# A change to a kernel

A Trainium2 kernel in raw Bass. Each change is traced through the code before it is run; then its result is given, and at the end why.

## The inputs

The reference program's inputs, by name, type and shape:

~~~text
x: float32 [2, 2048, 512]
ctx_1024: float32 [2, 128, 512]
L0_xattn_Wq: float32 [512, 512]
L0_xattn_bq: float32 [512]
L0_xattn_Wk: float32 [512, 512]
L0_xattn_bk: float32 [512]
L0_xattn_Wv: float32 [512, 512]
L0_xattn_bv: float32 [512]
L0_xattn_Wo: float32 [512, 512]
L0_xattn_bo: float32 [512]
L0_ffn_router_w: float32 [16, 512]
L0_ffn_correction_bias: float32 [16]
L0_ffn_gate_w: float32 [16, 512, 128]
L0_ffn_up_w: float32 [16, 512, 128]
L0_ffn_down_w: float32 [16, 128, 512]
L0_ffn_shared_gate_w: float32 [1024, 512]
L0_ffn_shared_up_w: float32 [1024, 512]
L0_ffn_shared_down_w: float32 [512, 1024]
~~~

## The kernel

This version passes the check below. Parts that the changes do not touch are left out, as marked.

~~~python
from contextlib import ExitStack
import numpy as np
import concourse.bass as bass
from concourse import mybir
F32 = mybir.dt.float32
F16 = mybir.dt.float16
ALU = mybir.AluOpType
ACT = mybir.ActivationFunctionType
AX_X = mybir.AxisListType.X
P = 128
B, L, D = 2, 2048, 512
M = 128
TOP_K = int(2 * np.log(L))
E, H = 16, 128
GROUPS, PER_GROUP, TOP_GROUPS, TOP_E = 4, 4, 2, 4
HS = 1024
SH = HS // H
KC = D // P
S = B * L
T = S // P
TB = 4
NB = S // (P * TB)
BLK = P * TB
NA = L // P
PTW = M + L + M
EARLY = L - BLK
STEPS = (((0, L // 2), (L // 2, EARLY)), ((0, EARLY),))
EPS = 1e-5
WS = 64.0
NP = S * TOP_E
BLOCKS = (NP + E * (P - 1)) // P
COLUMNS = BLOCKS + BLOCKS % 2
UNROLLED = 8
LOOPED = BLOCKS // UNROLLED - 1
WITH = 2
FIRST = 5
SPLIT = E // (FIRST - WITH)
HALF = NB // B
ORDER = (0, 2, 1, 3)
TURN_AT = (0, 2, 1, 3)
CW = 16
ATTEND = {1: 2, 3: 3, 5: 4, 7: 5, 9: 6, 11: 7}
NORM = {0: 1, **{g + 2: n for g, n in ATTEND.items()}}
THIRD_AHEAD = (3, 5)
ROUTE = {2: 1, **{g + 4: n for g, n in ATTEND.items()}}
CONVERT = {15: 1, **{g: 1 for g in range(17, 24)}, **{g: 1 for g in (25, 26, 28, 29, 31, 32, 35, 37)}}
PLACES = 22
HOT = {26: (0, 3), 27: (3, 6), 28: (6, 9), 29: (9, 11), 30: (11, 14), 31: (14, 17), 32: (17, 19), 33: (19, 22), 34: (22, 25),
       35: (25, 27), 36: (27, 30), 37: (30, 32)}
LAST = range(FIRST * SH, S // BLK * SH)
OLD = (6, 7, 7)
OUT_AT, IN_AT, QUARTER_AT = (10, 16, 22, 28), (36, 42, 48, 54), (60, 68, 76, 84)
OLD_IN = {-1: (0, 1), 0: (2, 3), 1: (4, 5), 2: (6, 7), 7: (8, 9), 9: (10, 11), 11: (12, 13), 12: (14, 15), 16: (16, 17), 18: (18, 19)}
X1_IN = {4: (24, 25), 5: (26, 27), 13: (28, 29), 14: (30, 31)}
TURN_IN = (3, 6, 8, 10)
PARTS_AT = (0, 4, *(6,) * 6, 4, *(6,) * 4, 4, 6, 6, 4, *(6,) * 6, 4)
RING = 4
SUM_AT = {(0, 0, 10): 1, (0, 0, 11): 2, **{(0, 1, n): i + 3 for i, n in enumerate((0, 1, 3, 4, 6, 7, 9, 10))},
          (1, 0, 11): 0, **{(1, 1, n): n + 11 for n in range(NA - 11)}}
WEIGHTS = {1: (3, 4), 2: (5,), 4: (6,), 5: (7,)}
WARM = 4
ID_MID = S / 2.0
ROUND = 12582912.0
GONE = -3.0e38
C_ID, C_ONES, C_J0, C_J1, C_IS, C_T = 0, 128, 132, 260, 388, 516
C_END = C_T + NA * P
R_EXP, R_BLK, R_TRI = 0, E, E + COLUMNS
R_END = R_TRI + P
def constants():
    c = np.zeros((P, C_END), np.float32)
    eye = np.eye(P, dtype=np.float32)
    c[:, C_ID:C_ID + P] = eye
    c[:, C_ONES:C_ONES + 4] = [1, 1, 1, -1]
    c[0, C_J0] = 1
    c[:, C_J1:C_J1 + P][1:, 1:] = eye[1:, 1:][::-1]
    scale = 1.0 / (4 * D)
    c[:, C_IS:C_IS + P] = eye * scale
    d = np.arange(L)
    hilbert = np.zeros(L)
    hilbert[1::2] = -2.0 / L / np.tan(np.pi * d[1::2] / L)
    q, p = np.arange(P)[:, None], np.arange(P)[None, :]
    for a in range(NA):
        c[:, C_T + a * P:C_T + (a + 1) * P] = scale * hilbert[(P * a + p - q) % L]
    r = np.zeros((P, R_END), np.float32)
    r[:, R_EXP:R_EXP + E] = np.arange(E)
    r[:, R_BLK:R_BLK + COLUMNS] = np.arange(COLUMNS)
    r[:, R_TRI:R_TRI + P] = q < p
    return c, r
class Links:
    def __init__(self, engine, semaphore):
        self.engine, self.semaphore, self.count = engine, semaphore, 0
    def start(self, instruction):
        self.count += 1
        instruction.then_inc(self.semaphore, 1)
    def wait(self):
        self.engine.wait_ge(self.semaphore, self.count)
    def done(self, instruction):
        self.start(instruction)
        self.wait()
def build(nc, x, ctxT, wk, wqT, wv, wo, biases, bo, cb, routerT, gu_w, dn_w, const, const_r, out):
    with ExitStack() as ctx:
        def sem(name):
            return ctx.enter_context(nc.semaphore(name))
        KB = 1024
        R1, R2, R3 = 48 * KB, 96 * KB, 65280
        arena = ctx.enter_context(nc.sbuf_tensor("arena", [P, (R1 + R2 + R3) // 4], F32))
        def view(offset, shape, dt=F32):
            n = int(np.prod(shape))
            v = arena[:, offset // 4:(offset + n * (2 if dt == F16 else 4)) // 4]
            if dt != F32:
                v = v.bitcast(dt)
            if len(shape) == 2:
                v = v.rearrange("p (a b) -> p a b", a=shape[0])
            elif len(shape) == 3:
                v = v.rearrange("p (a b c) -> p a b c", a=shape[0], b=shape[1])
            return v
        wk_sb, wq_sb = view(0, [KC, D]), view(8 * KB, [KC, D])
        wv_sb, wo_sb = view(16 * KB, [KC, D]), view(24 * KB, [KC, D])
        ctx_sb = view(32 * KB, [KC, B * M])
        kT, vT = view(36 * KB, [KC, B * M]), view(40 * KB, [KC, B * M])
        xn_b0 = view(0, [TB, D])
        gu_hi_s, gu_lo_s = view(0, [SH, 2 * D], F16), view(16 * KB, [SH, 2 * D], F16)
        dn_hi_s, dn_lo_s = view(32 * KB, [SH, D], F16), view(40 * KB, [SH, D], F16)
        o = R1
        x_sb = view(o, [T, D])
        xnT = [view(o + 64 * KB, [KC, BLK]), view(o + 72 * KB, [KC, BLK])]
        skew_c = [view(o + 80 * KB, [L]), view(o + 88 * KB, [L])]
        skew_d = [view(o + 88 * KB, [L]), view(24 * KB, [L])]
        xtb_c = view(o + 80 * KB, [2, 2 * KC, BLK], F16)
        gu_hi_r, gu_lo_r = view(o, [E, 2 * D], F16), view(o + 32 * KB, [E, 2 * D], F16)
        dn_hi_r, dn_lo_r = view(o + 64 * KB, [E, D], F16), view(o + 80 * KB, [E, D], F16)
        o1 = R1 + R2
        vo = view(o1 + 10368, [B, 2, D], F16)
        st = [view(o1 + 14464, [2, BLK], F16), view(o1 + 16512, [2, BLK], F16)]
        s_silu, s_h = view(o1, [BLK]), view(o1 + 2 * KB, [BLK])
        s_hb = view(o1 + 4 * KB, [2, 2, BLK], F16)
        zeros = view(o1, [BLK])
        scores = view(o1 + 8 * KB, [T * E])
        xtb_p = arena[:, (o1 + 10368) // 4:(o1 + 10368 + 32 * KB) // 4].bitcast(F16).rearrange(
            "p (j r) -> p j r", j=2)[:, :, 0:2 * KC * BLK].rearrange("p j (n q) -> p j n q", n=2 * KC)
        o2 = o1 + 18560
        pt = [view(o2, [PTW]), view(o1, [PTW])]
        c_sb, c_t = view(o2 + 9216, [C_T]), view(o2 + 16 * KB, [NA * P])
        hi16 = [view(o2, [TB, D], F16), view(o2 + 32 * KB, [TB, D], F16)]
        lo16 = [view(o2 + 4 * KB, [TB, D], F16), view(o + 76 * KB, [TB, D], F16)]
        biased, tmp, cnt, slot = (view(o2 + 2 * KB * i, [T * E]) for i in range(4))
        before_tile, so_far_b = view(o2, [(T + 1) * E], F16), view(o2 + 6 * KB, [T * E], F16)
        so_far = before_tile[:, E:]
# ... lines 149 to 164 left out
        top8_e = view(o + 91 * KB, [T, 8])
        picked = [view(o + 92 * KB + KB * i, [T * E], F16) for i in range(TOP_E)]
        hot_row = [view(o2 + KB * i, [TOP_E, P], F16) for i in range(4)]
        hot_blk = [view(o2 + 4 * KB + 2 * COLUMNS * TOP_E * i, [TOP_E, COLUMNS], F16) for i in range(3)]
        hot_blk.append(view(o1 + 8 * KB, [TOP_E, COLUMNS], F16))
        xgT = view(o3, [2, 2 * KC, P], F16)
        xd = [xg[:, 3, :], view(o1 + 4 * KB, [2 * D], F16)]
# ... lines 172 to 174 left out
        r_hb, r_hT = view(o3 + 10 * KB, [2, 2, H], F16), view(o3 + 11 * KB, [2, 2, P], F16)
        ybuf = [view(o + 8 * KB * r, [TOP_E, D]) for r in range(RING)]
        old = [view(o + 8 * KB * (RING + k), [TB, D]) for k in range(FIRST)]
        xt_end = view(o + 88 * KB, [2 * KC, BLK], F16)
        x1_end = {FIRST: x1b, **{k: view(o + 8 * KB * (RING + k - 1), [TB, D]) for k in range(FIRST + 1, NB)}}
        o4 = o3 + 12 * KB
        small = view(o4, [(R1 + R2 + R3 - o4) // 4])
        at = [0]
        def little(n, dt=F32):
            words = n if dt != F16 else (n + 1) // 2
            v = small[:, at[0]:at[0] + words]
            at[0] += words
            assert at[0] <= (R1 + R2 + R3 - o4) // 4
            return v if dt == F32 else v.bitcast(dt)
# ... lines 189 to 223 left out
        weights16 = little(2 * P, F16).rearrange("p (v n) -> p v n", v=2)
        places16 = little(COLUMNS, F16)
        token_id = little(T)
        token_now = little(8, I32)
        load_e, nblk, first_a, first_b, last_blk = (early[:, E * i:E * i + E] for i in range(5))
        bank = [ctx.enter_context(nc.psum_tensor(f"bank{i}", [P, 512], F32)) for i in range(8)]
        bank16 = [bk[:, :].bitcast(F16) for bk in bank]
        pt_dram = nc.dram_tensor("pt_dram", [B, P, PTW], F32)
        g_dram = nc.dram_tensor("g_dram", [B, 2, M + L], F16)
        xr_dram = nc.dram_tensor("xr_dram", [S, 2 * D], F16)
        x1_dram = nc.dram_tensor("x1_dram", [S, D], F32)
        x1s_dram = nc.dram_tensor("x1s_dram", [FIRST, P, TB, D], F32)
        y_dram = nc.dram_tensor("y_dram", [BLOCKS * P, D], F32)
        x_rows = x.rearrange("(q t p) d -> q p t d", t=TB, p=P)
        xr_rows = xr_dram.rearrange("(q t p) d -> q p t d", t=TB, p=P)
        x1_rows = x1_dram.rearrange("(q t p) d -> q p t d", t=TB, p=P)
        out_rows = out.rearrange("(q t p) d -> q p t d", t=TB, p=P)
        out_tiles = out.rearrange("(t p) d -> t p d", p=P)
        y_tiles = y_dram.rearrange("(n p) d -> n p d", p=P)
        def only(v, i, *rest):
            v = v[(slice(None), bass.ds(i, 1)) + rest]
            names = "abcd"[:len(v.shape) - 1]
            if len(v.shape) == 3:
                return v.rearrange("p a b -> p (a b)")
            return v.rearrange("p a b c -> p (a b) c")
        def item(d, i):
            d = d[bass.ds(i, 1)]
            if len(d.shape) == 3:
                return d.rearrange("a p n -> (a p) n")
            return d.rearrange("a p t n -> (a p) t n")
        def skewed(b, start, pitch, first, end):
            return bass.AP(pt_dram, b * P * PTW + start + first, [[pitch, P], [1, end - first]])
        s_const, s_tables, s_kw2 = sem("identity_in"), sem("tables_in"), sem("wk_in_2")
        s_kw, s_qw, s_vw, s_ow = (sem(n) for n in ("wk_in", "wq_in", "wv_in", "wo_in"))
        s_x = [sem(f"x_in{q}") for q in range(NB)]
        s_misc = sem("router_in")
        s_mm, s_mm_sb = sem("projection_done"), sem("projection_saved")
        s_var, s_std, s_xn = sem("var_ready"), sem("std_ready"), sem("xn_ready")
        s_nmr, s_xna = sem("shift_ready"), sem("xn_ready_by_act")
        s_tp, s_tp_sb = sem("transposed"), sem("transposes_saved")
        s_pt, s_pt_sb = sem("pt_done"), sem("pt_saved")
        s_ptw = [sem(f"pt_written{b}") for b in range(B)]
        s_pte = sem("pt_early_written")
        s_sk, s_sk2 = ([sem(f"skew_{part}_in{b}") for b in range(B)] for part in ("early", "late"))
        s_u, s_u_sb = sem("sums_done"), sem("sums_saved")
        s_ev, s_ev_sb = sem("even_done"), sem("even_saved")
        s_mT, s_mT_sb = sem("mean_done"), sem("mean_saved")
        s_cand, s_cand_in = sem("candidates_ready"), sem("candidates_in")
        s_best, s_exp = sem("best_ready"), sem("exp_done")
        s_list, s_list_in, s_tile_exp = sem("chosen_ready_by_tile"), sem("chosen_in_by_tile"), sem("tile_exp_done")
        s_total, s_inv = sem("total_spread"), sem("total_inverted")
        s_g, s_gw = sem("g_ready"), sem("g_written")
        s_xbo, s_warm, s_vo = sem("x_plus_bo"), sem("zeros_ready"), sem("vo_low_ready")
        s_st = [sem("circulant_in0"), sem("circulant_in1")]
        s_at, s_x1, s_bn = sem("attention_done"), sem("x1_ready"), sem("bn_stats_done")
        s_mv, s_rstd = sem("moments_ready"), sem("rstd_ready")
        s_xn0, s_hi0, s_lo0 = sem("block0_xn2_ready"), sem("block0_hi_ready"), sem("block0_lo_ready")
        s_var2, s_std2, s_xn2 = sem("var2_ready"), sem("std2_ready"), sem("xn2_ready")
        s_hi, s_lo = sem("xn2_hi_ready"), sem("xn2_lo_ready")
        s_tp2 = sem("xn2_turned")
        s_lg, s_lgs, s_lgl = sem("logits_done"), sem("logits_saved"), sem("low_logits_saved")
        s_x1w = sem("x1_written")
        s_xrw = [sem("xr_written0"), sem("xr_written1")]
        s_stage = [sem(f"stage_in{i}") for i in range(4)]
        s_stage_r = [sem("routed_stage_in0"), sem("routed_stage_in1")]
        s_whi, s_wlo = sem("shared_w_hi"), sem("shared_w_lo")
        s_wrd_r = sem("routed_w_read")
        s_whi_r, s_wlo_r = sem("routed_w_hi"), sem("routed_w_lo")
        s_rt = sem("router_split")
        s_sig, s_chosen, s_rank = sem("scores_ready"), sem("chosen_ready"), sem("ranks_done")
        s_sofar = sem("chosen_so_far_ready")
        s_expert, s_picked = sem("block_experts_ready"), sem("picked_used")
        s_hot, s_hot_used, s_tok = sem("one_hot_ready"), sem("one_hot_used"), sem("tokens_ready")
        s_token_now = sem("tokens_copied")
        s_ids = sem("token_ids_ready")
        s_dve = sem("dve_step")
        s_xt, s_x1i = sem("xt_in"), sem("x1_in")
        s_r0, s_r0a, s_r0d = sem("rows0_turned"), sem("rows0_saved_by_act"), sem("rows0_saved_by_dve")
        s_xq = {k: sem(f"xt_quarters_in{k}") for k in (FIRST + 1, FIRST + 2)}
        s_sg, s_su, s_ss, s_sh32 = sem("shared_gate"), sem("shared_up"), sem("shared_silu"), sem("shared_h32")
        s_shh, s_shl, s_sd = sem("shared_h_hi"), sem("shared_h_lo"), sem("shared_down")
        s_x1s, s_x1sw = sem("x1s_ready"), sem("x1s_written")
        s_xg = [sem(f"rows_gathered{r}") for r in range(3)]
        s_xd, s_dt = ([sem(f"fourth_rows_{n}{h}") for h in range(2)] for n in ("gathered", "turned"))
        s_tx, s_txe = sem("rows_turned"), sem("turned_rows_saved")
        s_rg, s_rs, s_rh = sem("routed_gate_up"), sem("routed_silu"), sem("routed_h32")
        s_ht, s_hte = sem("routed_h_turned"), sem("routed_h_turned_saved")
        s_rhh, s_rhl = sem("routed_h_hi"), sem("routed_h_lo")
        s_rd, s_ye = sem("routed_down"), sem("y_saved")
        s_yw = [sem(f"y_written{r}") for r in range(4)]
        s_yg = [sem(f"y_gathered{r}") for r in range(RING)]
        s_old = [sem(f"x1s_in{k}") for k in range(FIRST)]
        s_x1e = [sem(f"x1_in_late{k}") for k in range(NB - FIRST - 1)]
        s_ylast = [sem(f"last_y_gathered{e}") for e in range(TOP_E)]
        s_cmb = sem("result_added")
        s_fin = sem("last_down_done")
        s_out = sem("out_written")
        turns = []
        for k, olds in enumerate(OLD):
            turns += [(FIRST + k, (FIRST + k) * TB + t) for t in range(TB)]
            turns += [(FIRST + k, m) for m in range(sum(OLD[:k]), sum(OLD[:k + 1]))]
        of_block = [[n for n, (k, m) in enumerate(turns) if k == FIRST + b] for b in range(len(OLD))]
        def result(m):
            return old[m // TB][:, m % TB, :] if m < FIRST * TB else x1_end[m // TB][:, m % TB, :]
        block = ctx.enter_context(nc.Block())
        PARTS = ((0, 0), (0, 1), (1, 0))
        GATE_UP = ((0, 1), (6, 7))
        BANKS_FREE = (2, 0, 3, 1)
        FIRST_G = (3, 4, 5, 6)
        def stage_of(n):
            return n % 2 if n < TB else 2 + n % 2
        def on_tensor(s):
            return 3 * (s // 4) + s % 4
        def gate_up_bank(s, n):
            return bank[(6 if isinstance(s, int) and s < 2 else 2) + n % 2]
        def written(r):
            return 16 * len(range(r, BLOCKS, 4))
        def settled(engine):
            engine.wait_ge(s_const, 16)
        @block.sync
        def _(sp):
            def x_in(q):
                sp.dma_start(x_sb[:, TB * q:TB * q + TB, :], x_rows[q]).then_inc(s_x[q], 16)
            sp.dma_start(ctx_sb, ctxT).then_inc(s_kw, 16)
            sp.dma_start(wk_sb[:, 0:KC // 2, :], wk[:, 0:KC // 2, :]).then_inc(s_kw, 16)
            sp.dma_start(wk_sb[:, KC // 2:KC, :], wk[:, KC // 2:KC, :]).then_inc(s_kw2, 16)
            sp.dma_start(bias_sb, biases).then_inc(s_kw2, 16)
            x_in(0)
            sp.dma_start(wq_sb, wqT).then_inc(s_qw, 16)
            sp.dma_start(c_sb[:, 0:C_J0], const[:, 0:C_J0]).then_inc(s_const, 16)
            for q in range(1, HALF):
                x_in(q)
            sp.dma_start(c_sb[:, C_J0:C_T], const[:, C_J0:C_T]).then_inc(s_tables, 16)
            sp.dma_start(c_t, const[:, C_T:C_END]).then_inc(s_tables, 16)
            x_in(HALF)
            sp.dma_start(bo_sb, bo).then_inc(s_misc, 16)
            sp.dma_start(rt32, routerT).then_inc(s_misc, 16)
            sp.dma_start(cb_sb, cb).then_inc(s_misc, 16)
            sp.dma_start(cr_sb, const_r).then_inc(s_misc, 16)
            x_in(HALF + 1)
            sp.dma_start(wv_sb, wv).then_inc(s_vw, 16)
            def skew_early(n):
                lo, hi = STEPS[0][n]
                sp.wait_ge(s_pt_sb, hi // BLK)
                sp.dma_start(pt_dram[0][:, M + lo:M + hi], pt[0][:, M + lo:M + hi]).then_inc(s_ptw[0], 16)
                sp.wait_ge(s_ptw[0], 16 * (n + 1))
                sp.dma_start(skew_c[0][:, max(lo - M, 0):hi - M], skewed(0, 2 * M - 1, PTW - 1, max(lo - M, 0), hi - M)
                             ).then_inc(s_sk[0], 16)
                sp.dma_start(skew_d[0][:, max(lo, M):hi], skewed(0, 1, PTW + 1, max(lo, M), hi)).then_inc(s_sk[0], 16)
            def skew_late(b):
                sp.wait_ge(s_pt_sb, 4 * (b + 1))
                sp.dma_start(pt_dram[b][:, M + EARLY:PTW], pt[b][:, M + EARLY:PTW]).then_inc(s_ptw[b], 16)
                sp.dma_start(pt_dram[b][:, 0:M], pt[b][:, 0:M]).then_inc(s_ptw[b], 16)
                sp.wait_ge(s_ptw[b], 16 * (2 if b else len(STEPS[0]) + 2))
                sp.dma_start(skew_c[b][:, EARLY - M:L], skewed(b, 2 * M - 1, PTW - 1, EARLY - M, L)).then_inc(s_sk2[b], 16)
                sp.dma_start(skew_d[b][:, EARLY:L], skewed(b, 1, PTW + 1, EARLY, L)).then_inc(s_sk2[b], 16)
                sp.dma_start(skew_d[b][:, 0:M], skewed(b, 1, PTW + 1, 0, M)).then_inc(s_sk2[b], 16)
            def candidates_in(b):
                sp.wait_ge(s_cand, b + 1)
                sp.dma_start(row_c[b][0:1, :].rearrange("o (a n) -> o a n", n=CW), cand[0:NA, :]).then_inc(s_cand_in, 16)
            def chosen_in(b):
                sp.wait_ge(s_list, b + 1)
                sp.dma_start(chosen_l[0:NA, :], row_l[b][0:1, :].rearrange("o (a n) -> o a n", n=CW + 1)
                             ).then_inc(s_list_in, 16)
            def delays(b):
                sp.wait_ge(s_g, b + 1)
                sp.dma_start(g_dram[b, :, M:M + L].rearrange("v (a p) -> a v p", p=P), weights16[0:NA]).then_inc(s_gw, 16)
                sp.dma_start(g_dram[b:b + 1, :, 0:M], weights16[NA - 1:NA]).then_inc(s_gw, 16)
                sp.wait_ge(s_gw, 32 * (b + 1))
            def circulant(k, j):
                at = (k // HALF) * 2 * (M + L) + k % HALF * BLK + 1
                sp.dma_start(st[j], bass.AP(g_dram, at, [[1, P], [M + L, 2], [1, BLK]])).then_inc(s_st[j], 16)
            def x1_out(k):
                sp.wait_ge(s_x1, TB * (k + 1))
                sp.dma_start(x1_rows[k], x_sb[:, k * TB:k * TB + TB, :]).then_inc(s_x1w, 16)
            def second_norm_out(k, j):
                sp.wait_ge(*((s_hi, k) if k else (s_hi0, TB)))
                sp.dma_start(xr_rows[k][:, :, 0:D], hi16[j]).then_inc(s_xrw[j], 16)
                sp.wait_ge(*((s_lo, k) if k else (s_lo0, TB)))
                sp.dma_start(xr_rows[k][:, :, D:2 * D], lo16[j]).then_inc(s_xrw[j], 16)
            def next_circulant(k):
                sp.wait_ge(s_at, TB * (k - 1))
                circulant(k, k % 2)
            def turned(k, dst):
                sp.wait_ge(s_xrw[k % 2], 32 * (k // 2 + 1))
                return sp.dma_start_transpose(dst, xr_dram[k * BLK:(k + 1) * BLK, :])
            def for_router(k):
                sp.wait_ge(s_lg, k)
                turned(k, router_rows).then_inc(s_tp2, 16)
            def turned_in(k, dst):
                if k > 1:
                    sp.wait_ge(s_xt, 16 * (k - 1))
                turned(k, dst).then_inc(s_xt, 16)
            def x1_in(k):
                sp.dma_start(x1b, x1_rows[k]).then_inc(s_x1i, 16)
            def x1s_out(k):
                sp.wait_ge(s_x1s, TB * (k + 1))
                sp.dma_start(x1s_dram[k], x1b).then_inc(s_x1sw, 16)
            def routed_weights(n, j):
                if not isinstance(n, int) or n >= 2:
                    sp.wait_ge(s_wlo_r, n - 1)
                sp.dma_start(stage_r[j][:, 0:2 * D], item3(gu_w, SH + n)).then_inc(s_stage_r[j], 16)
                sp.dma_start(stage_r[j][:, 2 * D:3 * D], item3(dn_w, SH + n)).then_inc(s_stage_r[j], 16)
            def item3(d, i):
                return d[bass.ds(i, 1)].rearrange("a p n -> (a p) n")
# ... lines 429 to 487 left out
            def later_turned_in(k):
                turned_in(k, xtb_p[:, (k - WITH) % 2, :, :])
            def next_x1_in(k):
                sp.wait_ge(s_x1sw, 16 * (k + 1))
                x1_in(k + 1)
# ... lines 493 to 499 left out
            def y_out(s, r):
                sp.wait_ge(s_ye, s + 1)
                sp.dma_start(item(y_tiles, s), y_sb[r]).then_inc(s_yw[r], 16)
            def turn_fourth(g, h):
                settled(sp)
                sp.wait_ge(s_xd[h], 16 * (g // 2 + 1))
                if g >= 2:
                    sp.wait_ge(s_rg, 4 * g - 4)
                sp.dma_start_transpose(xdT[h], xd[h]).then_inc(s_dt[h], 16)
            def x1s_tile_out(k, t):
                sp.wait_ge(s_x1s, TB * k + BANKS_FREE.index(t) + 1)
                sp.dma_start(x1s_dram[k][:, t, :], x1b[:, t, :]).then_inc(s_x1sw, 16)
            def x1_tile_in(k, t):
                sp.dma_start(x1b[:, t, :], x1_rows[k][:, t, :]).then_inc(s_x1i, 16)
            def quarter_turned_in(k, dst, t):
                sp.dma_start_transpose(dst[:, :, t * P:t * P + P], xr_dram[(k * TB + t) * P:(k * TB + t + 1) * P, :]
                                       ).then_inc(s_xq[k], 16)
# ... lines 517 to 534 left out
            def old_in(k, t):
                sp.dma_start(old[k][:, t, :], x1s_dram[k][:, t, :]).then_inc(s_old[k], 16)
            def x1_late_in(k, t):
                sp.dma_start(x1_end[k][:, t, :], x1_rows[k][:, t, :]).then_inc(s_x1e[k - FIRST - 1], 16)
            def result_out(m):
                sp.dma_start(out_tiles[m], result(m)).then_inc(s_out, 16)
            def own_out(k):
                for t in range(TB):
                    sp.wait_ge(s_x1s, TB * k + t + 1)
                    result_out(k * TB + t)
# ... lines 545 to 551 left out
            loads(-1)
            for n, (k, m) in enumerate(turns):
                sp.wait_ge(s_cmb, TOP_E * (n + 1))
                if m < FIRST * TB:
                    result_out(m)
# ... lines 557 to 562 left out
        def _(pe):
            mm, turn = nc.tensor.matmul, nc.tensor.transpose
            def project(dst, lhs, rhs):
                for k in range(KC):
                    last = mm(dst, lhs(k), rhs(k), start=(k == 0), stop=(k == KC - 1))
                last.then_inc(s_mm, 1)
# ... lines 569 to 585 left out
            def column(v, k, b):
                return v[:, k, b * M:b * M + M]
            SUMS = (bank[6][:, 0:2 * NA], bank[4][:, 0:2 * NA])
            def skewed_sum(b, a):
                dst = SUMS[b][:, 2 * a:2 * a + 2]
                mm(dst, skew_c[b][:, a * P:a * P + P], c_sb[:, C_ONES:C_ONES + 2], start=True, stop=False)
                return mm(dst, skew_d[b][:, a * P:a * P + P], c_sb[:, C_ONES + 2:C_ONES + 4], start=False, stop=True)
            def project_and_sum(dst, lhs, rhs, tiles):
                for k in range(KC):
                    last = mm(dst, lhs(k), rhs(k), start=(k == 0), stop=(k == KC - 1))
                    if k < len(tiles):
                        summed = skewed_sum(0, tiles[k])
                last.then_inc(s_mm, 1)
                return summed
            def second_g_and_sum(c, tiles):
                project_and_sum(bank[4][:, c * M:c * M + M], lambda k: wq_sb[:, k, c * P:c * P + P],
                                lambda k: column(kT, k, 1), tiles)
            def value_part_and_sum(c, tiles):
                return project_and_sum(bank[5][:, c * M:c * M + M], lambda k: wv_sb[:, k, c * P:c * P + P],
                                       lambda k: column(ctx_sb, k, 0), tiles)
            def second_k(c):
                project(bank[7][:, c * M:c * M + M], lambda k: wk_sb[:, k, c * P:c * P + P], lambda k: column(ctx_sb, k, 1))
            def second_g(c):
                project(bank[4][:, c * M:c * M + M], lambda k: wq_sb[:, k, c * P:c * P + P], lambda k: column(kT, k, 1))
            def value_part(b, dst, c):
                project(dst[:, c * M:c * M + M], lambda k: wv_sb[:, k, c * P:c * P + P], lambda k: column(ctx_sb, k, b))
            def value_out(b, dst):
                project(dst[:, :], lambda k: column(vT, k, b), lambda k: wo_sb[:, k, :])
            def even_parts(b):
                pe.wait_ge(s_u_sb, 3 * (b + 1))
                e = bank[7][:, 0:2 * NA].rearrange("p (v a) -> p v a", v=2)
                mm(e, c_sb[:, C_ID:C_ID + P], sums, start=True, stop=False)
                mm(e, c_sb[:, C_J0:C_J0 + P], mirrored[:, :, 0:NA], start=False, stop=False)
                mm(e, c_sb[:, C_J1:C_J1 + P], mirrored[:, :, 1:NA + 1], start=False, stop=True).then_inc(s_ev, 1)
# ... lines 620 to 627 left out
            def spread_total(b, dst):
                pe.wait_ge(s_exp, b + 1)
                mm(dst, ones_row[0:1, :], total[0:1, :], start=True, stop=True).then_inc(s_total, 1)
            def attention(n, t, b):
                for m, (sv, vp) in enumerate(PARTS):
                    last = mm(bank[b][:, :], st[n % 2][:, sv, t * P:t * P + P], vo[:, n // HALF, vp, :],
                              start=(m == 0), stop=(m == 2))
                last.then_inc(s_at, 1)
# ... lines 636 to 784 left out
            def places():
                pe.wait_ge(s_sofar, 1)
                mm(bank[6][:, :], tri16, chosen, start=True, stop=False)
                mm(bank[6][:, :], ones16, before_tile[:, 0:T * E], start=False, stop=True)
                mm(bank[7][:, 0:E], ones16, so_far[:, (T - 1) * E:T * E], start=True, stop=True).then_inc(s_rank, 1)
            def tokens(tiles):
                for t in range(*tiles):
                    pe.wait_ge(s_hot, t + 1)
                    for i in range(TOP_E):
                        last = mm(bank[6][:, 0:COLUMNS], hot_row[t % 4][:, i, :], hot_blk[t % 4][:, i, :],
                                  start=(t == i == 0), stop=(t == T - 1 and i == TOP_E - 1))
                    last.then_inc(s_hot_used, 1)
            def next_attention(n, t):
                if t == 0:
                    pe.wait_ge(s_st[n % 2], 16 * (n // 2 + 1))
                pe.wait_ge(s_x1, n * TB + t)
                attention(n, t, 6)
# ... lines 802 to 853 left out
            def experts(at):
                return nc.values_load_multi_w_load_instructions(
                    blocks_e[0:1, bass.ds(at, 8)], engines=[mybir.EngineType.PE], min_val=0, max_val=E - 1,
                    skip_runtime_bounds_check_because="VectorE counts at most E - 1 experts before a block")[1]
# ... lines 858 to 958 left out
        def _(act):
            A = nc.scalar.activation
# ... lines 961 to 969 left out
            def first_std(q):
                act.wait_ge(s_var, q + 1)
                A(std8[q], var8[q], ACT.Sqrt).then_inc(s_std, 1)
# ... lines 973 to 987 left out
            def save_columns(dst, c, b, src, bias):
                if bias is None:
                    op = A(dst[:, c, b * M:b * M + M], src, ACT.Copy)
                else:
                    op = A(dst[:, c, b * M:b * M + M], src, ACT.Identity, bias=bias_sb[:, bias * KC + c:bias * KC + c + 1])
                op.then_inc(s_mm_sb, 1)
# ... lines 994 to 1034 left out
            def best_exp(b):
                act.wait_ge(s_best, b + 1)
                if b:
                    act.wait_ge(s_total, b)
                A(top_e[0:1, :], best[0:1, :], ACT.Exp, bias=negmax[0:1, :], accum_out=total[0:1, :]).then_inc(s_exp, 1)
            def tile_exp(b):
                act.wait_ge(s_list_in, 16 * (b + 1))
                if b:
                    act.wait_ge(s_gw, 32 * b)
                act.wait_ge(s_mT_sb, b + 1)
                A(weights[0:NA, :], meanT[0:NA, :], ACT.Exp, bias=chosen_l[0:NA, CW:CW + 1]).then_inc(s_tile_exp, 1)
# ... lines 1046 to 1058 left out
            def second_std(k):
                act.wait_ge(s_var2, k + 1)
                A(std, var_eps, ACT.Sqrt).then_inc(s_std2, 1)
            def second_hi(k, j):
                act.wait_ge(s_xn2, TB * k)
                if k >= 2:
                    act.wait_ge(s_xrw[j], 32 * (k // 2))
                A(hi16[j], xn, ACT.Copy).then_inc(s_hi, 1)
            def save_logits(k):
                act.wait_ge(s_lg, k + 1)
                dst = early if k < 2 else scores
                both = bank[7][:, 256:256 + 2 * TB * E].rearrange("p (t v e) -> p t v e", v=2, e=E)
                A(dst[:, k * TB * E:k * TB * E + TB * E].rearrange("p (t e) -> p t e", e=E), both[:, :, 1, :], ACT.Copy
                  ).then_inc(s_lgl, 1)
# ... lines 1073 to 1107 left out
            def silu(g):
                act.wait_ge(s_sg, g + 1)
                act.wait_ge(s_sh32, g)
                A(s_silu, bank[0][:, :], ACT.Silu, scale=1.0 / WS).then_inc(s_ss, 1)
            def h_hi(g):
                act.wait_ge(s_sh32, g + 1)
                if g >= 2:
                    act.wait_ge(s_sd, g - 1)
                A(s_hb[:, g % 2, 0, :], s_h, ACT.Copy).then_inc(s_shh, 1)
# ... lines 1117 to 1167 left out
            def save_y(s, n, before):
                act.wait_ge(s_rd, s + 1)
                if not isinstance(before, int) or before:
                    act.wait_ge(s_yw[n % 4], 16 * before)
                A(y_sb[n % 4], bank[6 + n % 2][:, :], ACT.Copy, scale=1.0 / WS).then_inc(s_ye, 1)
# ... lines 1173 to 1193 left out
        def _(dve):
            link = Links(dve, s_dve)
            V = nc.vector
            def save_sums(b):
                dve.wait_ge(s_u, b + 1)
                u = bank[4 if b else 6][:, 0:2 * NA].rearrange("p (a v) -> p v a", v=2)
                V.tensor_copy(sums, u).then_inc(s_u_sb, 1)
                V.tensor_copy(mirrored[:, :, 0:1], u[:, :, 0:1]).then_inc(s_u_sb, 1)
                V.tensor_copy(mirrored[:, :, 1:NA + 1], u[:, :, ::-1]).then_inc(s_u_sb, 1)
            def save_even(b):
                dve.wait_ge(s_ev, b + 1)
                V.tensor_copy(even_s, bank[7][:, 0:NA]).then_inc(s_ev_sb, 1)
                V.tensor_copy(even_w[:, 0:NA], bank[7][:, NA:2 * NA]).then_inc(s_ev_sb, 1)
                V.tensor_copy(even_w[:, NA:2 * NA], bank[7][:, NA:2 * NA]).then_inc(s_ev_sb, 1)
            def save_mean(b):
                dve.wait_ge(s_mT, b + 1)
                if b:
                    dve.wait_ge(s_tile_exp, b)
                V.tensor_copy(meanT[0:NA, :], bank[7][0:NA, 64:64 + P]).then_inc(s_mT_sb, 1)
# ... lines 1213 to 1251 left out
            def vo_low(b):
                dve.wait_ge(s_mm_sb, 23 + 5 * b)
                V.tensor_tensor(vo[:, b, 1, :], bank[5 if b else 7][:, :], vo[:, b, 0, :], ALU.subtract).then_inc(s_vo, 1)
            def invert_total(b):
                dve.wait_ge(s_total, b + 1)
                V.reciprocal(inv_b[:, b:b + 1], bank[6][:, 0:1] if b == 0 else bank[7][:, 200:201]).then_inc(s_inv, 1)
            def stats_of(q, tiles):
                dve.wait_ge(s_x[q], 16)
                for t in tiles:
                    link.start(V.bn_stats(stats[:, t, :], x_sb[:, q * TB + t, :]))
# ... lines 1262 to 1342 left out
            def save_rows(s, n, p):
                j = on_tensor(n) % 2
                dve.wait_ge(s_tx, p + 1)
                if not isinstance(s, int) or s >= 4 or n == 2:
                    dve.wait_ge(s_rg, s - (1 if n % 4 == 2 else 2))
                V.tensor_copy(xgT[:, j, :, :], bank16[j].rearrange("p (n q) -> p n q", n=2 * KC)).then_inc(s_txe, 1)
# ... lines 1349 to 1451 left out
            def tiles(v, n=E):
                return v.rearrange("p (t e) -> p t e", e=n)
# ... lines 1454 to 1496 left out
            expert = cr_sb[:, R_EXP:R_EXP + E].unsqueeze(1).broadcast_to([P, T, E])
            for i in range(TOP_E):
                link.start(V.tensor_tensor(tiles(picked[i]), expert, top8_e[:, :, i:i + 1].broadcast_to([P, T, E]),
                                           ALU.is_equal))
# ... lines 1501 to 1506 left out
            def counted_with(src, dst, d):
                link.start(V.tensor_copy(dst[:, 0:d * E], src[:, 0:d * E]))
                link.done(V.tensor_tensor(dst[:, d * E:], src[:, d * E:], src[:, 0:(T - d) * E], ALU.add))
            link.start(V.memset(before_tile[:, 0:E], 0.0))
            counted_with(chosen, so_far, 1)
            counted_with(so_far, so_far_b, 2)
            w3 = pair_w.rearrange("p (i t) -> p i t", i=TOP_E)
            for i in range(TOP_E):
                link.done(V.tensor_tensor(tmp, picked[i], scores, ALU.mult))
                link.done(V.tensor_reduce(w3[:, i, :], tiles(tmp), AX_X, ALU.add))
                if i in (0, 2):
                    chunk(21 + i // 2)
                if i == 0:
# ... lines 1520 to 1522 left out
                    V.engine_nop().then_inc(s_sofar, 1)
            link.done(V.tensor_reduce(tmp[:, 0:T], pair_w.rearrange("p (i t) -> p t i", i=TOP_E), AX_X, ALU.add))
            link.done(V.tensor_scalar(tmp[:, 0:T], tmp[:, 0:T], 1e-20, None, ALU.add))
            link.done(V.reciprocal(tmp[:, T:2 * T], tmp[:, 0:T]))
            link.done(V.tensor_tensor(w3, w3, tmp[:, T:2 * T].unsqueeze(1).broadcast_to([P, TOP_E, T]), ALU.mult))
            chunk(23)
            dve.wait_ge(s_rank, 1)
            def whole(v, src, low):
                link.done(V.tensor_scalar(v, src, 1.0 / P, low, ALU.mult, ALU.add))
                link.done(V.tensor_scalar(v, v, ROUND, ROUND, ALU.add, ALU.subtract))
# ... lines 1533 to 1541 left out
            link.done(V.tensor_tensor(first_b, last_blk, nblk, ALU.subtract))
            link.done(V.tensor_scalar(first_b, first_b, float(P), None, ALU.mult))
            link.done(V.tensor_tensor(tiles(slot), bank[6][:, :].rearrange("p (t e) -> p t e", e=E),
                                      first_b.unsqueeze(1).broadcast_to([P, T, E]), ALU.add))
            chunk(24)
            sl3 = pair_slot.rearrange("p (i t) -> p i t", i=TOP_E)
            for i in range(TOP_E):
                link.done(V.tensor_tensor(tmp, picked[i], slot, ALU.mult))
                link.done(V.tensor_reduce(sl3[:, i, :], tiles(tmp), AX_X, ALU.add))
            V.engine_nop().then_inc(s_picked, 1)
            chunk(25)
            whole(pair_blk, pair_slot, -0.5 + 0.5 / P)
            link.start(V.tensor_copy(row_of, pair_slot))
            link.done(V.scalar_tensor_tensor(pair_row, pair_blk, -float(P), pair_slot, ALU.mult, ALU.add))
            row3 = pair_row.rearrange("p (i t) -> p i t", i=TOP_E)
            def one_hots(t):
                q = t % 4
                if t >= 4:
                    dve.wait_ge(s_hot_used, t - 3)
                V.tensor_tensor(hot_row[q], places16[:, 0:P].unsqueeze(1).broadcast_to([P, TOP_E, P]),
                                row3[:, :, t:t + 1].broadcast_to([P, TOP_E, P]), ALU.is_equal)
                for e in range(TOP_E):
                    last = V.tensor_scalar(hot_blk[q][:, e, :], places16, pair_blk[:, t + e * T:t + e * T + 1],
                                           token_id[:, t:t + 1], ALU.is_equal, ALU.mult)
                last.then_inc(s_hot, 1)
            one_hots(0)
            for g, of_chunk in HOT.items():
                chunk(g)
                for t in range(max(of_chunk[0], 1), of_chunk[1]):
                    one_hots(t)
            chunk(38)
            dve.wait_ge(s_hot_used, T)
            V.tensor_scalar(token_of, bank[6][:, 0:COLUMNS], ID_MID, None, ALU.add).then_inc(s_tok, 1)
            link.done(V.memset(counted, 0.0))
            for e in range(E - 1):
                link.done(V.scalar_tensor_tensor(counted, cr_sb[:, R_BLK:R_BLK + COLUMNS], last_blk[:, e:e + 1],
                                                 counted, ALU.is_ge, ALU.add))
            link.start(V.memset(blocks_e[:, COLUMNS:COLUMNS + 8], 0))
            link.done(V.tensor_copy(blocks_e[:, 0:COLUMNS], counted))
            V.engine_nop().then_inc(s_expert, 1)
            chunk(39)
            def hidden(s, n):
                j = n % 2
                dve.wait_ge(s_rs, s + 1)
                if not isinstance(s, int) or s >= 2:
                    dve.wait_ge(s_rhh, s - 1)
                    dve.wait_ge(s_rhl, s - 1)
                V.scalar_tensor_tensor(r_h[:, j, :], gate_up_bank(s, n)[:, H:2 * H], 1.0 / WS, r_silu[:, j, :], ALU.mult, ALU.mult
                                       ).then_inc(s_rh, 1)
                dve.wait_ge(s_rhh, s + 1)
                V.tensor_tensor(r_hb[:, j, 1, :], r_h[:, j, :], r_hb[:, j, 0, :], ALU.subtract).then_inc(s_rhl, 1)
            def save_h(s, n):
                j = n % 2
                dve.wait_ge(s_ht, s + 1)
                if not isinstance(s, int) or s >= 2:
                    dve.wait_ge(s_rd, s - 1)
                V.tensor_copy(r_hT[:, j, :, :], bank16[4 + j][:, 0:2 * P].rearrange("p (v q) -> p v q", v=2)
                              ).then_inc(s_hte, 1)
            save_rows(1, 1, 1)
            hidden(0, 0)
            shared_sum(FIRST - 1, BANKS_FREE[0:2])
            save_rows(2, 2, 2)
            hidden(1, 1)
            shared_sum(FIRST - 1, BANKS_FREE[2:3])
            save_h(0, 0)
            shared_sum(FIRST - 1, BANKS_FREE[3:4])
            for s in range(1, UNROLLED):
                if (s + 2) % 4 != 3:
                    save_rows(s + 2, s + 2, on_tensor(s + 2))
                hidden(s + 1, s + 1)
                save_h(s, s)
            with dve.Fori(1, LOOPED + 1) as i:
                for n in range(UNROLLED):
                    if (n + 2) % 4 != 3:
                        save_rows(UNROLLED * i + n + 2, n + 2, 6 * i + on_tensor(n + 2))
                    hidden(UNROLLED * i + n + 1, n + 1)
                    save_h(UNROLLED * i + n, n)
            for s in range(UNROLLED * (LOOPED + 1), BLOCKS):
                if s + 2 < BLOCKS and (s + 2) % 4 != 3:
                    save_rows(s + 2, s + 2, on_tensor(s + 2))
                if s == BLOCKS - 2:
                    save_h(s, s)
                    hidden(s + 1, s + 1)
                    continue
                if s + 1 < BLOCKS:
                    hidden(s + 1, s + 1)
                save_h(s, s)
            def combine(p):
                n, e = p // TOP_E, p % TOP_E
                k, m = turns[n]
                if n == len(turns) - 1:
                    dve.wait_ge(s_ylast[e], 16)
                elif e == 0:
                    dve.wait_ge(s_yg[n % RING], 16 * TOP_E * (n // RING + 1))
                if e == 0:
                    if m < FIRST * TB:
                        dve.wait_ge(s_old[m // TB], 16 * TB)
                    elif k == FIRST:
                        dve.wait_ge(s_x1i, 16 * (FIRST + TB))
                    else:
                        dve.wait_ge(s_x1e[k - FIRST - 1], 16 * TB)
                else:
                    dve.wait_ge(s_cmb, p)
                acc, w = result(m), pair_w[:, m + e * T:m + e * T + 1]
                V.scalar_tensor_tensor(acc, ybuf[n % RING][:, e, :], w, acc, ALU.mult, ALU.add).then_inc(s_cmb, 1)
            def hidden_at(n, between):
                dve.wait_ge(s_ss, n + 1)
                dve.wait_ge(s_su, n + 1)
                dve.wait_ge(s_shh, n)
                dve.wait_ge(s_shl, n)
                V.scalar_tensor_tensor(s_h, bank[GATE_UP[n % 2][1]][:, :], 1.0 / WS, s_silu, ALU.mult, ALU.mult
                                       ).then_inc(s_sh32, 1)
                for p in between:
                    combine(p)
                dve.wait_ge(s_shh, n + 1)
                V.tensor_tensor(s_hb[:, n % 2, 1, :], s_h, s_hb[:, n % 2, 0, :], ALU.subtract).then_inc(s_shl, 1)
            def sum_at(k):
                dve.wait_ge(s_cmb, TOP_E * (of_block[k - FIRST][TB - 1] + 1))
                if k < NB - 1:
                    dve.wait_ge(s_sd, SH * (k + 1))
                for t in range(TB):
                    if k == NB - 1:
                        dve.wait_ge(s_fin, t + 1)
                    acc = x1_end[k][:, t, :]
                    V.scalar_tensor_tensor(acc, bank[2 + t][:, :], 1.0 / WS, acc, ALU.mult, ALU.add).then_inc(s_x1s, 1)
            for n in LAST:
                k, c = n // SH, n % SH
                at = n - LAST[0]
                parts = range(sum(PARTS_AT[:at]), sum(PARTS_AT[:at + 1]))
                ahead = 0 if c == 0 else 1
                hidden_at(n, parts[:ahead])
                if c == 0 and k > FIRST:
                    sum_at(k - 1)
                for p in parts[ahead:]:
                    combine(p)
            sum_at(NB - 1)
        @block.gpsimd
        def _(pool):
            pool.iota(token_int, pattern=[[P, T]], base=0, channel_multiplier=1).then_inc(s_ids, 1)
            pool.wait_ge(s_misc, 64)
            def add_bo(q):
                pool.wait_ge(s_xn, 2 * (q + 1))
                pool.wait_ge(s_xna, 2 * (q + 1))
                for t in range(TB):
                    xq = x_sb[:, q * TB + t, :]
                    pool.tensor_tensor(xq, xq, bo_sb, ALU.add).then_inc(s_xbo, 1)
            def second_norm_lo(k, j):
                pool.wait_ge(s_hi, k)
                if k >= 2:
                    pool.wait_ge(s_xrw[j], 32 * (k // 2))
                pool.tensor_tensor(lo16[j], xn, hi16[j], ALU.subtract).then_inc(s_lo, 1)
            def shared_weights_in(n):
                j = stage_of(n)
                pool.dma_start(stage_gu[j], gu_w[n]).then_inc(s_stage[j], 16)
                pool.dma_start(stage_dn[j], dn_w[n]).then_inc(s_stage[j], 16)
            pool.wait_ge(s_xn, 2 * 4)
            for q in range(5):
                add_bo(q)
            pool.wait_ge(s_mm, 18)
            pool.wait_ge(s_st[0], 16)
            for n in range(2):
                shared_weights_in(n)
            add_bo(5)
            pool.wait_ge(s_lo0, TB)
            add_bo(6)
            pool.wait_ge(s_pte, 16)
            pool.wait_ge(s_u, 1)
            pool.wait_ge(s_mm, 28)
            pool.dma_start(skew_c[1][:, 0:EARLY - M], skewed(1, 2 * M - 1, PTW - 1, 0, EARLY - M)).then_inc(s_sk[1], 16)
            pool.dma_start(skew_d[1][:, M:EARLY], skewed(1, 1, PTW + 1, M, EARLY)).then_inc(s_sk[1], 16)
            pool.wait_ge(s_wlo, 1)
            shared_weights_in(2)
            add_bo(7)
            pool.wait_ge(s_wlo, 2)
            shared_weights_in(3)
            pool.wait_ge(s_pt, NB)
            pool.wait_ge(s_sk2[1], 48)
            for n in range(4, 6):
                shared_weights_in(n)
            pool.wait_ge(s_shl, 1)
            second_norm_lo(1, 1)
            for n in range(6, SH):
                pool.wait_ge(s_wlo, n - 1)
                shared_weights_in(n)
            for n in range(2, NB):
                second_norm_lo(n, n % 2)
            def routed_weights_lo(n, j):
                pool.wait_ge(s_whi_r, n + 1)
                pool.tensor_tensor(only(gu_lo_r, n), stage_r[j][:, 0:2 * D], only(gu_hi_r, n), ALU.subtract)
                pool.tensor_tensor(only(dn_lo_r, n), stage_r[j][:, 2 * D:3 * D], only(dn_hi_r, n), ALU.subtract
                                   ).then_inc(s_wlo_r, 1)
            for first in (0, E // 2):
                if first:
                    pool.wait_ge(s_picked, 1)
                with pool.Fori(first // 2, (first + E // 2) // 2) as i:
                    for j in range(2):
                        routed_weights_lo(2 * i + j, j)
            pool.wait_ge(s_tok, 1)
            def copy_tokens(s, r):
                pool.tensor_copy(token_now[:, r:r + 1], token_of[:, bass.ds(s, 1)]).then_inc(s_token_now, 1)
            def gather(s, r, at, dst, done, following):
                pool.wait_ge(s_token_now, at + 1)
                if following is not None:
                    copy_tokens(following, (r + 1) % 8)
                pool.indirect_dma_start(
                    out=dst, out_offset=None, in_=xr_dram[:, :],
                    in_offset=bass.IndirectOffsetOnAxis(ap=token_now[:, r:r + 1], axis=0)).then_inc(done, 16)
            IN_EIGHT = (3, 0, 1, 2, 7, 4, 5, 6)
            order = [s for g in range(0, BLOCKS, 4) for s in (g + 3, g, g + 1, g + 2) if s < BLOCKS]
            def gather_known(at):
                s = order[at]
                if s % 4 == 3:
                    dst, done = xd[s // 4 % 2], s_xd[s // 4 % 2]
                    if s == 7:
                        pool.wait_ge(s_sd, FIRST * SH)
                    if s > 7:
                        pool.wait_ge(s_dt[s // 4 % 2], 16 * (s // 8))
                else:
                    dst, done = xg[:, s % 4, :], s_xg[s % 4]
                    if s >= 4:
                        pool.wait_ge(s_tx, on_tensor(s) - 2)
                gather(s, at % 8, at, dst, done, order[at + 1] if at + 1 < BLOCKS else None)
            copy_tokens(order[0], 0)
            for at in range(UNROLLED):
                gather_known(at)
            with pool.Fori(1, LOOPED + 1) as i:
                for r, n in enumerate(IN_EIGHT):
                    if n % 4 == 3:
                        dst, done = xd[n // 4], s_xd[n // 4]
                        pool.wait_ge(s_dt[n // 4], 16 * i)
                    else:
                        dst, done = xg[:, n % 4, :], s_xg[n % 4]
                        pool.wait_ge(s_tx, 6 * i + on_tensor(n) - 2)
                    after = UNROLLED * i + IN_EIGHT[r + 1] if r < 7 else UNROLLED * i + UNROLLED + IN_EIGHT[0]
                    gather(UNROLLED * i + n, r, UNROLLED * i + r, dst, done, after)
            for at in range(UNROLLED * (LOOPED + 1), BLOCKS):
                gather_known(at)
            for r in range(4):
                pool.wait_ge(s_yw[r], written(r))
            pool.wait_ge(s_rd, BLOCKS)
            for n, (k, m) in enumerate(turns):
                if n >= RING:
                    pool.wait_ge(s_cmb, TOP_E * (n - RING + 1))
                for e in range(TOP_E):
                    pool.indirect_dma_start(
                        out=ybuf[n % RING][:, e, :], out_offset=None, in_=y_dram[:, :],
                        in_offset=bass.IndirectOffsetOnAxis(ap=row_of[:, e * T + m:e * T + m + 1], axis=0)
                    ).then_inc(s_ylast[e] if n == len(turns) - 1 else s_yg[n % RING], 16)
def kernel(x, ctx_1024, L0_xattn_Wq, L0_xattn_bq, L0_xattn_Wk, L0_xattn_bk, L0_xattn_Wv, L0_xattn_bv,
           L0_xattn_Wo, L0_xattn_bo, L0_ffn_router_w, L0_ffn_correction_bias, L0_ffn_gate_w, L0_ffn_up_w,
           L0_ffn_down_w, L0_ffn_shared_gate_w, L0_ffn_shared_up_w, L0_ffn_shared_down_w):
    import concourse.bacc as bacc
    from concourse.bass_utils import run_bass_kernel_spmd
    def chunks(w):
        w = np.asarray(w)
        return np.ascontiguousarray(w.reshape(-1, P, w.shape[-1]).transpose(1, 0, 2))
    def columns(v):
        return np.asarray(v).reshape(-1, P).T
    def rows(v):
        return np.ascontiguousarray(np.broadcast_to(np.asarray(v)[None, :], (P, len(v))))
    ctx = np.asarray(ctx_1024)[:, ::-1, :].reshape(B * M, D)
    gate = np.concatenate([np.asarray(L0_ffn_shared_gate_w).reshape(SH, H, D).transpose(0, 2, 1),
                           np.asarray(L0_ffn_gate_w)])
    up = np.concatenate([np.asarray(L0_ffn_shared_up_w).reshape(SH, H, D).transpose(0, 2, 1),
                         np.asarray(L0_ffn_up_w)])
    gu = np.concatenate([gate, up], axis=2).reshape(SH + E, KC, P, 2 * H).transpose(0, 2, 1, 3)
    dn = np.concatenate([np.asarray(L0_ffn_shared_down_w).T.reshape(SH, H, D), np.asarray(L0_ffn_down_w)])
    const, const_r = constants()
    arrays = {
        "x": np.ascontiguousarray(np.asarray(x).reshape(S, D)),
        "ctxT": chunks(ctx.T),
        "wk": chunks(L0_xattn_Wk), "wqT": chunks(np.asarray(L0_xattn_Wq).T),
        "wv": chunks(L0_xattn_Wv), "wo": chunks(L0_xattn_Wo),
        "biases": np.ascontiguousarray(np.concatenate(
            [columns(L0_xattn_bq), columns(L0_xattn_bk), columns(L0_xattn_bv)], axis=1)),
        "bo": rows(L0_xattn_bo), "cb": rows(L0_ffn_correction_bias),
        "routerT": np.ascontiguousarray(chunks(np.asarray(L0_ffn_router_w).T).reshape(P, KC * E)),
        "gu_w": np.ascontiguousarray(gu.reshape(SH + E, P, 2 * D)),
        "dn_w": np.ascontiguousarray(dn),
        "const": const, "const_r": const_r,
    }
    nc = bacc.Bacc("TRN2", target_bir_lowering=False, num_devices=1)
    args = {n: nc.dram_tensor(f"in_{n}", a.shape, F32, kind="ExternalInput").ap() for n, a in arrays.items()}
    out = nc.dram_tensor("out", (S, D), F32, kind="ExternalOutput").ap()
    build(nc, out=out, **args)
    got = run_bass_kernel_spmd(nc, [{f"in_{n}": a for n, a in arrays.items()}], core_ids=[0])
    return got.results[0]["out"].reshape(B, L, D)
~~~

## The check

Each version is built for the chip and then run in the instruction-level simulator with its race detector on. The run must end, and the outputs must be finite and agree with the reference within bounds. A version can fail by a data race, a semaphore race, a deadlock, NaN or inf, wrong values, a read of memory that it has not written, or a refusal by the build. The simulator fills memory that was never written with NaN and refuses most reads of bytes that still belong to an earlier tile. The race detector takes semaphore waits and drains, with what follows from them, as order. Queue order serves between TensorE's matmuls and transposes, except in the row-tile case below; on another engine it does not order a compute instruction's write after an earlier compute instruction's read, whatever the distance. It also counts as data races, when nothing orders them, two engines on one PSUM bank and 32-partition quadrant, reads included; two matmuls from different row tiles of one tiling mode into one bank and quadrant; and two Pool instructions in which different Q7 cores both read or both write the same 16 partitions, the cores being counted from each operand's start partition. A wait on an engine's compute instruction covers its earlier compute instructions. Most reads of SBUF or PSUM bytes last written under another tensor's name are refused, padding included.

## Change 1, to the kernel above

~~~diff
--- before.py
+++ after.py
@@ -55,6 +55,7 @@
 TURN_IN = (3, 6, 8, 10)
 PARTS_AT = (0, 4, *(6,) * 6, 4, *(6,) * 4, 4, 6, 6, 4, *(6,) * 6, 4)
 RING = 4
+IN_FLIGHT = 3
 SUM_AT = {(0, 0, 10): 1, (0, 0, 11): 2, **{(0, 1, n): i + 3 for i, n in enumerate((0, 1, 3, 4, 6, 7, 9, 10))},
           (1, 0, 11): 0, **{(1, 1, n): n + 11 for n in range(NA - 11)}}
 WEIGHTS = {1: (3, 4), 2: (5,), 4: (6,), 5: (7,)}
@@ -311,10 +312,9 @@
         s_rhh, s_rhl = sem("routed_h_hi"), sem("routed_h_lo")
         s_rd, s_ye = sem("routed_down"), sem("y_saved")
         s_yw = [sem(f"y_written{r}") for r in range(4)]
-        s_yg = [sem(f"y_gathered{r}") for r in range(RING)]
         s_old = [sem(f"x1s_in{k}") for k in range(FIRST)]
         s_x1e = [sem(f"x1_in_late{k}") for k in range(NB - FIRST - 1)]
-        s_ylast = [sem(f"last_y_gathered{e}") for e in range(TOP_E)]
+        s_ye_in = [sem(f"y_gathered_of_choice{e}") for e in range(TOP_E)]
         s_cmb = sem("result_added")
         s_fin = sem("last_down_done")
         s_out = sem("out_written")
@@ -1629,10 +1629,7 @@
             def combine(p):
                 n, e = p // TOP_E, p % TOP_E
                 k, m = turns[n]
-                if n == len(turns) - 1:
-                    dve.wait_ge(s_ylast[e], 16)
-                elif e == 0:
-                    dve.wait_ge(s_yg[n % RING], 16 * TOP_E * (n // RING + 1))
+                dve.wait_ge(s_ye_in[e], 16 * (n + 1))
                 if e == 0:
                     if m < FIRST * TB:
                         dve.wait_ge(s_old[m // TB], 16 * TB)
@@ -1779,14 +1776,18 @@
             for r in range(4):
                 pool.wait_ge(s_yw[r], written(r))
             pool.wait_ge(s_rd, BLOCKS)
+            def landed(i):
+                pool.wait_ge(s_ye_in[i % TOP_E], 16 * (i // TOP_E + 1))
             for n, (k, m) in enumerate(turns):
                 if n >= RING:
                     pool.wait_ge(s_cmb, TOP_E * (n - RING + 1))
                 for e in range(TOP_E):
+                    if n * TOP_E + e >= IN_FLIGHT:
+                        landed(n * TOP_E + e - IN_FLIGHT)
                     pool.indirect_dma_start(
                         out=ybuf[n % RING][:, e, :], out_offset=None, in_=y_dram[:, :],
                         in_offset=bass.IndirectOffsetOnAxis(ap=row_of[:, e * T + m:e * T + m + 1], axis=0)
-                    ).then_inc(s_ylast[e] if n == len(turns) - 1 else s_yg[n % RING], 16)
+                    ).then_inc(s_ye_in[e], 16)
 def kernel(x, ctx_1024, L0_xattn_Wq, L0_xattn_bq, L0_xattn_Wk, L0_xattn_bk, L0_xattn_Wv, L0_xattn_bv,
            L0_xattn_Wo, L0_xattn_bo, L0_ffn_router_w, L0_ffn_correction_bias, L0_ffn_gate_w, L0_ffn_up_w,
            L0_ffn_down_w, L0_ffn_shared_gate_w, L0_ffn_shared_up_w, L0_ffn_shared_down_w):
~~~

### Trace

1. The diff, hunk by hunk.
- Hunk 1 adds the constant `IN_FLIGHT = 3`.
- Hunk 2 drops `s_yg` (4 semaphores, one per ring slot) and `s_ylast` (4), and adds `s_ye_in` (4, one per choice `e`).
- Hunk 3, VectorE `combine`: the two-branch wait becomes `dve.wait_ge(s_ye_in[e], 16 * (n + 1))` for every `n` and `e`. It guards the read of `ybuf[n % RING][:, e, :]`.
- Hunk 4, GpSimd tail: adds `landed(i)`, a wait on `s_ye_in[i % 4]` for `16 * (i // 4 + 1)`, placed before gather `i = 4n + e` with argument `i - 3`. Each gather now increments `s_ye_in[e]` by 16. Destinations, offsets, shapes and the `s_cmb` wait are untouched.

2. Counts. `OLD = (6, 7, 7)` and `TB = 4` give `len(turns) = 12 + 20 = 32`, so 128 gathers. `PARTS_AT` adds up as 0 + 4 + 36 + 4 + 24 + 4 + 12 + 4 + 36 + 4 = 128 over 24 entries, and `LAST = range(40, 64)` has 24 steps. So `combine(p)` runs for p = 0..127 in order. Each `s_ye_in[e]` ends at 16 × 32 = 512. The last VectorE wait, n = 31, asks for 512, which is reached. The semaphore total falls by 4.

3. Can two gathers be in flight on one semaphore? The Trainium skill, "DMA: Bandwidth & Descriptors", states that when two DMAs in flight share a semaphore, the later one's early engine completions can fill the count, so a wait may pass before the earlier DMA has landed. Gathers i and i + 4 share `s_ye_in[e]`. The GpSimd queue by hand:
- i = 0, 1, 2: no wait; they go to `s_ye_in[0]`, `[1]`, `[2]`.
- i = 3: `landed(0)` waits `s_ye_in[0] >= 16`; only gather 0 has been issued on it.
- i = 4 (n = 1, e = 0): `landed(1)` waits `s_ye_in[1] >= 16`; the gather then adds to `s_ye_in[0]`. The wait that covers gather 0 stood before i = 3, earlier on the same sequencer.
- i = 5: `landed(2)`; it adds to `s_ye_in[1]`, whose gather 1 was waited for before i = 4.
- i = 7 (n = 1, e = 3): `landed(4)` waits `s_ye_in[0] >= 32`; it adds to `s_ye_in[3]`, whose gather 3 was waited for before i = 6 by `landed(3)`, `s_ye_in[3] >= 16`.
- i = 66 (n = 16, e = 2): `landed(63)` waits `s_ye_in[3] >= 256`; gather 62 was waited for before i = 65 with `s_ye_in[2] >= 256`.
- i = 127: `landed(124)` waits `s_ye_in[0] >= 512`; gather 123 was waited for before i = 126 with `s_ye_in[3] >= 496`.

In general `landed(i - 4)` precedes gather i − 1 and therefore gather i. The same page places a DMA's semaphore waits on the issuing sequencer before dispatch, so gather i is not issued until gather i − 4 has posted all 16. One gather at most is open per semaphore, because `IN_FLIGHT` is below `TOP_E`.

4. Can the GpSimd waits themselves be met by a different increment? `landed(j)` stands before gather j + 3, and the next increment of that semaphore comes from gather j + 4, which follows the wait in the queue. At the wait the semaphore can hold at most `16 * (j // 4 + 1)`, exactly the threshold. These waits are unambiguous.

5. The VectorE wait. `combine(p)` asks `s_ye_in[e] >= 16 * (n + 1)`. GpSimd runs ahead of VectorE by up to `RING = 4` turns: while VectorE has not yet reached `combine(0)`, gathers 0..15 may all be issued, so `s_ye_in[0]` may read 64 when the wait for 16 is evaluated. Could a later gather's increments supply part of the 16? Gather 4 is issued only after GpSimd has seen 16 from gather 0 alone. So the value 16 is reached by gather 0's increments on every schedule, 32 by gather 4's, and for n = 31 the value 512 by gather 124 + e. A `wait_ge` that finds a larger value still implies that the needed gather landed. The increments on one semaphore form a chain ordered by the `landed` waits, and no semaphore is cleared or decremented. How the detector treats a `wait_ge` overtaken by later, chained increments the Trainium skill does not say; the argument above rests on the chain alone.

6. What went with the removed branch? The old wait at e == 0 covered all four gathers of turn n at once. Now each `combine` waits for its own slice: it reads `ybuf[n % RING][:, e, :]`, written by gather (n, e), and waits on that gather's semaphore. For p = 5 (n = 1, e = 1) the wait is `s_ye_in[1] >= 32`, gather 5, slot 1, slice 1. Each slice is 512 floats and disjoint from those still being written. The waits on `s_old`, `s_x1i`, `s_x1e` and `s_cmb` stay. No read has lost its writer.

7. Write after read on the ring. Gather (n, e) overwrites slot `n % 4`, last read by `combine` of turn n − 4. `pool.wait_ge(s_cmb, TOP_E * (n - RING + 1))` is kept: n = 4 waits for 4, n = 31 for 112, which is the end of turn 27. The earlier DMA write to the same slice is ordered through that read as well. The first use of `ybuf` still follows `pool.wait_ge(s_rd, BLOCKS)` and the `s_yw` waits.

8. Deadlock? `landed` waits only for gathers already issued on the same queue, and a DMA in flight needs no further semaphore. The wait on `s_cmb` for turn n needs turn n − 4 combined, which needs gathers up to 4(n − 4) + 3, all issued earlier. VectorE's `combine(p)` needs gather p, which needs only `combine` calls 13 or more places back. No new wait on TensorE, ScalarE or the sync queue appears, so no cycle is added.

9. The tail. Gathers 125, 126 and 127 get no `landed` wait from GpSimd, but `combine(125..127)` waits for 512 on `s_ye_in[1..3]`, so every gather is waited for before the results leave.

10. Leftover names. The diff removes every printed use of `s_yg` and `s_ylast`. The bodies of `loads`, `down_at` and `gate_up_at` are partly left out and are not guessed at. The new semaphore names `y_gathered_of_choice0..3` clash with none printed. `landed` is defined before its first call, and its argument is never negative. No operand or buffer is new, so no space sum is needed.

11. Weighing. No data race, cycle or unwritten read was found, and the arithmetic is unchanged. The riskiest new access is VectorE's read of `ybuf` behind a cumulative wait on a semaphore shared by 32 successive DMAs with the producer running ahead. It is closed by `landed(n * TOP_E + e - IN_FLIGHT)`, which with `IN_FLIGHT = 3` makes GpSimd see gather i − 4 complete before gather i is issued. The remaining risk is a semaphore race report on that wait. The forecast is that the version passes.

Verdict before the run: it passes the check (chance of passing: 88 in 100).

### Result

The version passed the check. It also gave the right result on a Trainium2 chip.

## Why change 1 passed

A near version failed with a semaphore race:

~~~text
SemaphoreRace: Pool (I-21980) waits for semaphore $238 y_gathered0 >= 16, which can be met by Pool (I-21971) (incremented it to 16) and also by Pool (I-21977) (incremented it to 48): on hardware the wait may pass after either.
~~~

From that version to this one:

~~~diff
--- before.py
+++ after.py
@@ -313,8 +313,7 @@
         s_rd, s_ye = sem("routed_down"), sem("y_saved")
         s_yw = [sem(f"y_written{r}") for r in range(4)]
-        s_yg = [sem(f"y_gathered{r}") for r in range(RING)]
         s_old = [sem(f"x1s_in{k}") for k in range(FIRST)]
         s_x1e = [sem(f"x1_in_late{k}") for k in range(NB - FIRST - 1)]
-        s_ylast = [sem(f"last_y_gathered{e}") for e in range(TOP_E)]
+        s_ye_in = [sem(f"y_gathered_of_choice{e}") for e in range(TOP_E)]
         s_cmb = sem("result_added")
         s_fin = sem("last_down_done")
@@ -1631,8 +1630,5 @@
                 n, e = p // TOP_E, p % TOP_E
                 k, m = turns[n]
-                if n == len(turns) - 1:
-                    dve.wait_ge(s_ylast[e], 16)
-                elif e == 0:
-                    dve.wait_ge(s_yg[n % RING], 16 * TOP_E * (n // RING + 1))
+                dve.wait_ge(s_ye_in[e], 16 * (n + 1))
                 if e == 0:
                     if m < FIRST * TB:
@@ -1782,9 +1778,5 @@
             pool.wait_ge(s_rd, BLOCKS)
             def landed(i):
-                n, e = i // TOP_E, i % TOP_E
-                if n == len(turns) - 1:
-                    pool.wait_ge(s_ylast[e], 16)
-                else:
-                    pool.wait_ge(s_yg[n % RING], 16 * (TOP_E * (n // RING) + e + 1))
+                pool.wait_ge(s_ye_in[i % TOP_E], 16 * (i // TOP_E + 1))
             for n, (k, m) in enumerate(turns):
                 if n >= RING:
@@ -1796,5 +1788,5 @@
                         out=ybuf[n % RING][:, e, :], out_offset=None, in_=y_dram[:, :],
                         in_offset=bass.IndirectOffsetOnAxis(ap=row_of[:, e * T + m:e * T + m + 1], axis=0)
-                    ).then_inc(s_ylast[e] if n == len(turns) - 1 else s_yg[n % RING], 16)
+                    ).then_inc(s_ye_in[e], 16)
 def kernel(x, ctx_1024, L0_xattn_Wq, L0_xattn_bq, L0_xattn_Wk, L0_xattn_bk, L0_xattn_Wv, L0_xattn_bv,
            L0_xattn_Wo, L0_xattn_bo, L0_ffn_router_w, L0_ffn_correction_bias, L0_ffn_gate_w, L0_ffn_up_w,
~~~

The weak place is a wait for part of a DMA semaphore's total. The Trainium skill, "DMA: Bandwidth & Descriptors", states the rule: when DMAs in flight share a semaphore, a later one's increments can fill the count before the earlier one has landed.

In the near version the four gathers of every turn but the last all incremented `s_yg[n % RING]`. `landed(0)`, placed before gather 3, waited for 16 × (4 × 0 + 0 + 1) = 16, while gathers 0, 1 and 2 were open on `y_gathered0` and took it to 16, 32 and 48. It is the only GpSimd wait for 16 on that semaphore, so it is I-21980. The values 16 and 48 in the message match gathers 0 and 2. The original kernel shared `s_yg` in the same way, but VectorE waited only for a turn's whole total, `16 * TOP_E * (n // RING + 1)`. The `s_cmb` wait held back the slot's next gathers.

Here `.then_inc(s_ye_in[e], 16)` puts gathers i and i + 4 on one semaphore. `landed(n * TOP_E + e - IN_FLIGHT)` makes GpSimd see gather i − 4 complete before it issues gather i − 1. One gather at most is open per semaphore, so `16 * (i // TOP_E + 1)` is first reached by gather i alone. This also makes the wait in `combine` exact. The run on the chip gave the right result.

The trace in hindsight. Steps 3 and 4 decided it: the wait for gather i − 4 precedes the next increment of its semaphore. The counts hold on recount: 32 turns, 128 gathers, 512 per semaphore, 496 for gather 123, 112 for turn 31. Step 3 credits `IN_FLIGHT` being "below `TOP_E`". By the code, a value of 4 would also chain the increments (not run).

The result settles the doubt of steps 5 and 11: the detector accepts VectorE's `wait_ge` when later increments are chained behind GpSimd's waits. Step 10 rested on left-out lines for stale uses of `s_yg` and `s_ylast`, and the names `down_at` and `gate_up_at` that it cites do not occur in the printed code. The version built and ran, so none is reached.

To carry over. When a change adds waits for single DMAs on a shared semaphore, list the DMAs open on that semaphore at each wait. The wait is exact only if it asks for the total of all those that can have been issued when it passes, or if each increment that it does not count is ordered after the wait or after the increments that it counts.
